# A change to a kernel

A Trainium2 kernel in Tile for eight cores. Each change is traced through the code before it is run; then its result is given, and at the end why.

## The inputs

From the reference program:

~~~python
kernel_name = 'mk_xattn_seq_d2_seqx_r4_41b850'
~~~

The reference program's inputs, by name, type and shape, before any split over the cores:

~~~text
x: bfloat16 [8, 512, 256]
ctx_1024: bfloat16 [8, 1024, 256]
L0_xattn_W_qkv: bfloat16 [768, 256]
L0_xattn_b_qkv: bfloat16 [768]
L0_xattn_W_o: bfloat16 [256, 256]
L0_xattn_b_o: bfloat16 [256]
L0_xattn_ln_gamma: bfloat16 [256]
L0_xattn_ln_beta: bfloat16 [256]
L1_xattn_Wq: bfloat16 [256, 256]
L1_xattn_bq: bfloat16 [256]
L1_xattn_Wk: bfloat16 [256, 256]
L1_xattn_bk: bfloat16 [256]
L1_xattn_Wv: bfloat16 [256, 256]
L1_xattn_bv: bfloat16 [256]
L1_xattn_Wo: bfloat16 [256, 256]
L1_xattn_bo: bfloat16 [256]
L1_xattn_ln_gamma: bfloat16 [256]
L1_xattn_ln_beta: bfloat16 [256]
~~~

## The kernel

This version passes the check below.

~~~python
import concourse.bass as bass
from concourse import mybir
BF = mybir.dt.bfloat16
F32 = mybir.dt.float32
I32 = mybir.dt.int32
ALU = mybir.AluOpType
ACTF = mybir.ActivationFunctionType
AX = mybir.AxisListType
ET = mybir.EngineType
ALL8 = ("core_a", "core_b", "hbm")
GROUPS = [list(range(8))]
LO, HI, FAR = 1e-25, 1e30, (4 * 70.0) ** 2
def input_shard_spec():
    return {"x": (ALL8, None, None), "ctx_1024": (ALL8, None, None)}
def kernel(tc, ins, outs):
    from contextlib import ExitStack
    import struct
    from concourse.libnrt import PhysicalAddress, get_dma_mask_from_physical, logical_to_physical_core_id
    nc = tc.nc
    P = 128
    NQT, NKT, QB = 4, 8, 256
    two_ones = struct.unpack("<f", struct.pack("<I", 0x3F803F80))[0]
    V, A, G, T, S = nc.vector, nc.scalar, nc.gpsimd, nc.tensor, nc.sync
    with ExitStack() as es:
        const = es.enter_context(tc.tile_pool(name="const", bufs=1))
        work = es.enter_context(tc.tile_pool(name="work", bufs=2))
        pp = es.enter_context(tc.tile_pool(name="pp", bufs=7))
        es.enter_context(tc.manual_schedule(engines={ET.PE, ET.Activation, ET.DVE, ET.SP}))
        ct = lambda shape, dt, name: const.tile(shape, dt, name=name)
        wt = lambda shape, dt, name, bufs=None: work.tile(shape, dt, name=name, tag=name, bufs=bufs)
        wqk = [ct([P, 2, 256], BF, f"wqk{i}") for i in range(2)]
        wq0, wk0 = ([w[:, i, :] for w in wqk] for i in range(2))
        wv0 = ct([P, 2, 256], BF, "wv0")
        w3 = ins["L0_xattn_W_qkv"]
        ctx = [ct([P, n, 256], BF, f"ctx{i}") for i, n in enumerate((2, 2, 4))]
        csrc = ins["ctx_1024"][0, :, :].rearrange("(p t) c -> p t c", p=P)
        xs = [ct([P, 2, 256], BF, f"xs{i}") for i in range(2)]
        xsrc = ins["x"][0, :, :].rearrange("(p t) c -> p t c", p=P)
        bqkv = ins["L0_xattn_b_qkv"]
        csplit = lambda ap: ap.rearrange("(c p) -> c p", p=P)
        brow0 = ct([6, P], BF, "brow0")
        zero = ct([P, 512], BF, "zero")
        V.memset(zero[:].bitcast(F32), 0.0)
        A.preload_act_table_set("natural_log_exp_and_others")
        qksrc = w3[0:512, :].rearrange("(t h p) c -> h p t c", t=2, p=P)
        S.dma_start(out=ctx[0][:], in_=csrc[:, 0:2, :])
        S.dma_start(out=wqk[0][:], in_=qksrc[0])
        S.dma_start(out=xs[0][:], in_=xsrc[:, 0:2, :])
        S.dma_start(out=brow0[:], in_=csplit(bqkv[:]))
        S.dma_start(out=ctx[1][:], in_=csrc[:, 2:4, :])
        S.dma_start(out=ctx[2][:], in_=csrc[:, 4:8, :])
        S.dma_start(out=wqk[1][:], in_=qksrc[1])
        S.dma_start(out=wv0[:], in_=w3[512:768, :].rearrange("(t p) c -> p t c", p=P))
        S.dma_start(out=xs[1][:], in_=xsrc[:, 2:4, :])
        u32 = lambda ap: ap.bitcast(F32)
        ident = ct([P, P], BF, "ident")
        G.memset(u32(ident[:]), two_ones)
        G.affine_select(out=ident[:], in_=ident[:], compare_op=ALU.is_equal, fill=0.0, base=0,
                        pattern=[[-1, P]], channel_multiplier=1)
        wqT = [ct([P, 2, 2, 2, 4, 2, 16], BF, f"wqT{l}") for l in range(2)]
        V.memset(u32(wqT[0][:].rearrange("p c a e j f d -> p (c a e j f d)")), 0.0)
        vaug = [[ct([P, 2, 16, 32], BF, f"vaug{l}_{k}") for k in range(NKT // 2)] for l in range(2)]
        for k in range(NKT // 2):
            G.memset(u32(vaug[0][k][:].rearrange("p k h e -> p (k h) e"))[:, :, 8:16], two_ones)
        brow1 = ct([10, P], BF, "brow1")
        for k, n in enumerate(("bq", "bk", "ln_gamma", "ln_beta", "bv")):
            G.dma_start(out=brow1[2 * k:2 * k + 2, :], in_=csplit(ins["L1_xattn_" + n][:]))
        wo = [ct([P, 2, 256], BF, f"wo{l}") for l in range(2)]
        S.dma_start(out=wo[0][:], in_=ins["L0_xattn_W_o"][:, :].rearrange("(t p) c -> p t c", p=P))
        w1 = {"Wo": wo[1]}
        for n in ("Wk", "Wv", "Wq"):
            w1[n] = ct([P, 2, 256], BF, "w1" + n)
        for n in ("Wk", "Wv", "Wq", "Wo"):
            S.dma_start(out=w1[n][:], in_=ins["L1_xattn_" + n][:, :].rearrange("(t p) c -> p t c", p=P))
        bc = {}
        for n, key in (("bo0", "L0_xattn_b_o"), ("g0", "L0_xattn_ln_gamma"), ("b0", "L0_xattn_ln_beta"), ("bo1", "L1_xattn_bo")):
            bc[n] = ct([P, 256], BF, "bc_" + n)
            (G if n == "bo1" else S).dma_start(out=bc[n][:], in_=ins[key][:].partition_broadcast(P))
        ones = ct([P, P], F32, "ones")
        G.memset(ones[:], 1.0)
        G.memset(u32(wqT[1][:].rearrange("p c a e j f d -> p (c a e j f d)")), 0.0)
        wop = [ct([P, 2, 4, 4, 32], BF, f"wop{l}") for l in range(2)]
        for l in range(2):
            G.memset(u32(wop[l][:].rearrange("p o g j e -> p (o g j e)")), 0.0)
        for k in range(NKT // 2):
            G.memset(u32(vaug[1][k][:].rearrange("p k h e -> p (k h) e"))[:, :, 8:16], two_ones)
        bT0 = ct([P, 6], F32, "bT0")
        bT1 = ct([P, 10], F32, "bT1")
        qb = [ct([P, 2, 2], F32, f"qb{l}") for l in range(2)]
        emask = ct([P, 2], F32, "emask")
        def bias_cols(l, alloc=None):
            src, n, dst = ((brow0, 6, bT0), (brow1, 10, bT1))[l]
            ps = (alloc or mtile)(n, BF)
            T.transpose(ps[:], src[:], ident[0:n, 0:n])
            V.tensor_copy(dst[:], ps[:])
            V.tensor_tensor(qb[l][:], dst[:, 0:2].unsqueeze(2).to_broadcast([P, 2, 2]),
                            emask[:].unsqueeze(1).to_broadcast([P, 2, 2]), ALU.mult)
        def copy(out, in_, eng):
            A.copy(out, in_) if eng is A else eng.tensor_copy(out, in_)
        ctxT = [ct([P, 2, 512], BF, f"ctxT{i}") for i in range(2)]
        xT = [ct([P, 2, QB], BF, f"xT{i}") for i in range(2)]
        kT = [[ct([P, 1024], BF, f"kT{l}_{a}") for a in range(2)] for l in range(2)]
        qT = [[[ct([P, 2, QB], BF, f"qT{l}_{b}_{a}") for a in range(2)] for b in range(2)] for l in range(2)]
        turn, main = [0], {}
        def on(bank, n, dt):
            return (bank if dt == F32 else bank.bitcast(dt))[:, 0:n]
        def warm(n):
            for _ in range(n):
                T.matmul(main["misc"][(turn[0] + 1) % len(main["misc"])][:], ident[:], ctxT[0][:, 0, :], start=True, stop=True)
        def mtile(n, dt):
            turn[0] = (turn[0] + 1) % len(main["misc"])
            return on(main["misc"][turn[0]][:], n, dt)
        def bank(ap):
            return lambda n, dt: on(ap, n, dt)
        def t_ctx(i, eng, alloc=mtile):
            ps = alloc(512, BF)
            src, k0 = ctx[min(i, 2)], 2 * max(i - 2, 0)
            for c in range(2):
                for k in range(2):
                    T.transpose(ps[:, (2 * c + k) * P:(2 * c + k + 1) * P], src[:, k0 + k, c * P:(c + 1) * P], ident[:])
            copy(ctxT[i // 2][:, :, (i % 2) * 256:(i % 2 + 1) * 256], ps[:].rearrange("p (c k) -> p c k", c=2), eng)
        def t_x(i, eng, alloc=mtile):
            ps = alloc(512, BF)
            for c in range(2):
                for k in range(2):
                    T.transpose(ps[:, (2 * c + k) * P:(2 * c + k + 1) * P], xs[i][:, k, c * P:(c + 1) * P], ident[:])
            copy(xT[i][:].rearrange("p c q -> p (c q)"), ps[:], eng)
        def t_xh(i, k, eng, alloc):
            ps = alloc(256, BF)
            for c in range(2):
                T.transpose(ps[:, c * P:(c + 1) * P], xs[i][:, k, c * P:(c + 1) * P], ident[:])
            copy(xT[i][:, :, k * P:(k + 1) * P], ps[:].rearrange("p (c q) -> p c q", c=2), eng)
        def t_w(src, dst, eng, alloc=mtile):
            ps = alloc(512, BF)
            for c in range(2):
                for o in range(2):
                    T.transpose(ps[:, (2 * c + o) * P:(2 * c + o + 1) * P], src[:, o, c * P:(c + 1) * P], ident[:])
            copy(dst[:].rearrange("p c o -> p (c o)"), ps[:], eng)
        def t_wq(srcs, dst, engs, halves=(0, 1), alloc=mtile):
            n = len(halves)
            ps = alloc(256 * n, BF)
            for c in range(2):
                for k, o in enumerate(halves):
                    T.transpose(ps[:, (n * c + k) * P:(n * c + k + 1) * P], srcs[o][:, c * P:(c + 1) * P], ident[:])
            v = ps[:].rearrange("p (c n j e d) -> p c n j e d", c=2, n=n, j=4, e=2)
            for e in range(2):
                for k, o in enumerate(halves):
                    copy(dst[:, :, o, e, :, e, :], v[:, :, k, :, e, :], engs[e])
        def t_wh(src, dst, o, eng, alloc=mtile):
            ps = alloc(256, BF)
            for c in range(2):
                T.transpose(ps[:, c * P:(c + 1) * P], src[:, c * P:(c + 1) * P], ident[:])
            copy(dst[:, :, o * P:(o + 1) * P], ps[:].rearrange("p (c o) -> p c o", c=2), eng)
        def evac(out, ps, scale, b, eng):
            if eng is A:
                A.activation(out, ps, ACTF.Identity, bias=b, scale=(1.0 if scale is None else scale))
            elif scale is None:
                V.tensor_scalar(out, ps, b, None, ALU.add)
            else:
                V.tensor_scalar(out, ps, scale, b, ALU.mult, ALU.add)
        def proj_k(l, a, lo, n, w, scale, eng, alloc=mtile):
            ps = alloc(n, F32)
            h, r = lo // 512, lo % 512
            for c in range(2):
                T.matmul(ps[:], w[:, c, a * P:(a + 1) * P], ctxT[h][:, c, r:r + n], start=(c == 0), stop=(c == 1))
            evac(kT[l][a][:, lo:lo + n], ps[:], scale, (bT0, bT1)[l][:, 2 + a:3 + a], eng)
        def q_mm(l, a, e, srcT, ps, qs=slice(0, QB)):
            for c in range(2):
                T.matmul(ps, wqT[l][:, c, a, e].rearrange("p j f d -> p (j f d)"), srcT[:, c, qs], start=(c == 0), stop=(c == 1))
        def proj_q1(l, b, a, e, srcT, scale, eng, alloc=mtile, qs=slice(0, QB)):
            ps = alloc(qs.stop - qs.start, F32)
            q_mm(l, a, e, srcT, ps[:], qs)
            evac(qT[l][b][a][:, e, qs], ps[:], scale, qb[l][:, a, e:e + 1], eng)
        def proj_q(l, b, a, srcT, scale, alloc=mtile):
            ps = alloc(2 * QB, F32)
            for e in range(2):
                q_mm(l, a, e, srcT, ps[:, e * QB:(e + 1) * QB])
            v = ps[:].rearrange("p (e q) -> p e q", e=2)
            bias = qb[l][:, a, :].unsqueeze(2).to_broadcast([P, 2, QB])
            if scale is None:
                V.tensor_tensor(qT[l][b][a][:], v, bias, ALU.add)
            else:
                V.scalar_tensor_tensor(qT[l][b][a][:], v, scale, bias, ALU.mult, ALU.add)
        def proj_v(l, kp, w, scale, eng, alloc=mtile):
            ps = alloc(512, F32)
            for kk in range(2):
                kt = 2 * kp + kk
                for c in range(2):
                    T.matmul(ps[:, kk * 256:(kk + 1) * 256], ctxT[kt // 4][:, c, (kt % 4) * P:(kt % 4 + 1) * P], w[:, c, :], start=(c == 0), stop=(c == 1))
            o = vaug[l][kp][:, :, :, 0:16]
            v = ps[:].rearrange("p (k h d) -> p k h d", k=2, d=16)
            if scale is None:
                copy(o, v, eng)
            else:
                V.tensor_scalar(o, v, scale, None, ALU.mult)
        plain = [(g, kp) for g in range(4) for kp in range(4)]
        first = [(g, kp) for h in range(2) for g in range(2) for kp in (2 * h, 2 * h + 1)] + plain[8:]
        short = [(g, kp) for g in range(4) for kp in range(2)]
        pair = [(g, kp) for g in (0, 2) for kp in range(2)]
        blocks = {(0, 0): (0, 256, first), (0, 1): (256, 256, plain), (1, 0): (0, 256, plain), (1, 1): (256, 128, short), (1, 2): (384, 64, pair), (1, 3): (448, 64, pair)}
        units = [(l, b, g, kp, j) for (l, b), (_, _, order) in blocks.items() for g, kp in order for j in range(4)]
        pvord = list(range(0, 8)) + list(range(16, 24)) + list(range(8, 16)) + list(range(24, len(units)))
        steps, p0 = [], 0
        while p0 < len(units):
            n = min(2 if len(steps) % 2 else 3, len(units) - p0)
            steps.append(list(range(p0, p0 + n)))
            p0 += n
        onT, where = {}, {}
        def scores(s):
            st = main["st2"] if s % 2 else main["st3"]
            for kk in range(4):
                for i, u in enumerate(steps[s]):
                    l, b, g, kp, j = units[u]
                    q0, n, order = blocks[(l, b)]
                    w = 128 if order is pair else n
                    if kk * w < 512:
                        kt, q = kp * (512 // w) + kk, q0 % QB
                        src = qT[l][q0 // QB][g // 2][32 * j:32 * j + 32, :, q:q + n]
                        out = st[:, i, kk * w:(kk + 1) * w]
                        T.matmul(out.rearrange("p (e q) -> p e q", e=2) if order is pair else out,
                                 kT[l][g // 2][32 * j:32 * j + 32, kt * P:(kt + 1) * P],
                                 src if order is pair else src[:, g % 2, :], start=True, stop=True)
        def expo(s):
            n = len(steps[s])
            st = main["st2"] if s % 2 else main["st3"]
            pt = pp.tile([P, n, 512], BF, name=f"pt{s % 2}", tag=f"pt{s % 2}")
            A.activation(pt[:], st[:, 0:n], ACTF.Exp, scale=0.25)
            for i, u in enumerate(steps[s]):
                where[u] = (pt, i)
        ymid = ct([P, 256 + 20], BF, "ymid")
        stat = ymid[:, 256:272].rearrange("p (s k) -> p s k", s=2)
        G.memset(stat[:, 0, :], 0.0)
        G.memset(stat[:, 1, :], 1.0)
        blk = ct([P, P], BF, "blk")
        G.memset(u32(blk[:]), 0.0)
        for j in range(4):
            G.memset(blk[32 * j:32 * j + 32, 32 * j:32 * j + 32], 1.0)
        mk, mke = ct([P, 2], F32, "mk"), ct([P, 2, 2], BF, "mke")
        qsq = ct([P, 2, 2, P], BF, "qsq")
        qmax = ct([P, 4], F32, "qmax")
        def bound_k(a):
            V.tensor_reduce(mk[:, a:a + 1], kT[1][a][:], AX.X, ALU.max, apply_absolute_value=True)
            q = qT[1][1][a][:, :, P:2 * P]
            G.tensor_tensor(qsq[:, a], q, q, ALU.mult)
            if a == 1:
                V.tensor_tensor(mk[:], mk[:], mk[:], ALU.mult)
                V.tensor_tensor(mke[:], mk[:].unsqueeze(2).to_broadcast([P, 2, 2]), emask[:].unsqueeze(1).to_broadcast([P, 2, 2]), ALU.mult)
        def bound():
            ps = mtile(512, F32)
            T.matmul(ps[:], blk[:], qsq[:].rearrange("p a e q -> p (a e q)"), start=True, stop=True)
            V.tensor_reduce(qmax[:], ps[:].rearrange("p (g q) -> p g q", g=4), AX.X, ALU.max)
            ps = mtile(4, F32)
            T.matmul(ps[:], blk[:], mke[:].rearrange("p a e -> p (a e)"), start=True, stop=True)
            V.tensor_tensor(ymid[:, 272:276], ps[:], qmax[:], ALU.mult)
        def norm(n, dst, watch=True):
            k = n // 32
            t1, rec, t2 = (wt([P, k, m], d, f"{name}_{n}") for name, m, d in (("t1", 32, F32), ("rec", 1, F32), ("t2", 32, BF)))
            V.transpose(t1[:].rearrange("p b e -> p (b e)"), main["acc"][:, 0:n])
            V.reciprocal(rec[:], t1[:, :, 16:17])
            V.tensor_tensor(t2[:], t1[:], rec[:].to_broadcast([P, k, 32]), ALU.mult)
            V.transpose(dst, t2[:].rearrange("p b e -> p (b e)"))
            if watch:
                V.tensor_tensor(stat[:, 0, 0:k], stat[:, 0, 0:k], t1[:, :, 16], ALU.max)
                V.tensor_tensor(stat[:, 1, 0:k], stat[:, 1, 0:k], t1[:, :, 16], ALU.min)
        def norm_last(dst):
            t1, rec, t2 = ([ct([P, 2, m], d, f"{name}l{e}") for e in range(2)] for name, m, d in (("t1", 32, F32), ("rec", 1, F32), ("t2", 32, BF)))
            for e in range(2):
                V.transpose(t1[e][:].rearrange("p b e -> p (b e)"), (main["acc"], main["acc1"])[e][:, 0:64])
            for e in range(2):
                V.reciprocal(rec[e][:], t1[e][:, :, 16:17])
            for e in range(2):
                V.tensor_tensor(t2[e][:], t1[e][:], rec[e][:].to_broadcast([P, 2, 32]), ALU.mult)
            for e in range(2):
                V.transpose(dst[:, e, :], t2[e][:].rearrange("p b e -> p (b e)"))
        def pv_last(us):
            l, b, g, kp = units[us[0]][:4]
            n = blocks[(l, b)][1]
            def products(us, e):
                for kk in range(4):
                    for u in us:
                        j, (pt, i), kt = units[u][4], where[u], 4 * kp + kk
                        T.matmul((main["acc"], main["acc1"])[e][32 * j:32 * j + 32, 0:n],
                                 vaug[l][kt // 2][:, kt % 2, (g // 2) * 8 + 2 * j + e, :], pt[:, i, 128 * kk + n * e:128 * kk + n * (e + 1)],
                                 start=(kt == 0), stop=(kt == NKT - 1))
            for part in ([us] if kp == 0 else [us[:-1], us[-1:]]):
                for e in range(2):
                    products(part, e)
            if kp == 1:
                norm_last(onT[(l, b)][:, g:g + 2, :])
        def pv(us):
            if us[0] >= len(units) - 8:
                return pv_last(us)
            l, b, g, kp = units[us[0]][:4]
            n = blocks[(l, b)][1]
            if (l, b) not in onT:
                onT[(l, b)] = ct([P, 4, n], BF, f"onT{l}_{b}")
            order = blocks[(l, b)][2]
            w = 4 if order is pair else 512 // n
            def product(u, e, kk):
                kp, j = units[u][3:]
                pt, i = where[u]
                h, kt, c = (g // 2) * 8 + 2 * j + g % 2 + e, kp * w + kk, 512 // w * kk + n * e
                T.matmul(main["acc"][32 * j:32 * j + 32, n * e:n * (e + 1)], vaug[l][kt // 2][:, kt % 2, h, :], pt[:, i, c:c + n],
                         start=(kt == 0), stop=(kt == NKT - 1))
            for kk in range(w):
                for u in us:
                    product(u, 0, kk)
            if (kp + 1) * w == NKT:
                if order is pair:
                    for k, kk in [(k, kk) for k in range(2) for kk in range(w)]:
                        for u in us:
                            product(u - 4 * (1 - k), 1, kk)
                    norm(2 * n, onT[(l, b)][:, g:g + 2, :].rearrange("p g q -> p (g q)"), watch=False)
                elif units[us[-1]][4] == 3:
                    norm(n, onT[(l, b)][:, g, :])
        def out_proj(o, w, t, rows=(0, P)):
            lo, hi = rows
            ps = mtile(256, F32)
            for g in range(4):
                T.matmul(ps[lo:hi], o[:, g, t * P:t * P + hi - lo], w[:, g, :], start=(g == 0), stop=(g == 3))
            return ps
        woT = [ct([P, 4, 256], BF, f"woT{l}") for l in range(2)]
        woTp = [ct([P, 2, 256], BF, f"woTp{l}") for l in range(2)]
        bof = [ct([P, 256], F32, f"bof{l}") for l in range(2)]
        def wo_pad(l, src):
            for o in range(2):
                for a in range(2):
                    G.tensor_copy(wop[l][:, o, 2 * a:2 * a + 2, :, 0:16].rearrange("p e j d -> p j e d"),
                                  src[:, o, a * P:(a + 1) * P].rearrange("p (j e d) -> p j e d", e=2, d=16))
        def t_wo(l, eng):
            ps = mtile(1024, BF)
            for g in range(4):
                for o in range(2):
                    T.transpose(ps[:, (2 * g + o) * P:(2 * g + o + 1) * P], wop[l][:, o, g].rearrange("p j e -> p (j e)"), ident[:])
            copy(woT[l][:].rearrange("p g o -> p (g o)"), ps[:], eng)
        bvl = [ct([P, 2, P], BF, f"bvl{l}") for l in range(2)]
        def bv_lhs(l):
            for c in range(2):
                V.tensor_copy(bvl[l][:, c, :], (bT0[:, 4 + c:5 + c], bT1[:, 8 + c:9 + c])[l].to_broadcast([P, P]))
        def bo_fold(l, scale, bcast):
            ps = mtile(256, F32)
            for c in range(2):
                T.matmul(ps[:], bvl[l][:, c, :], woTp[l][:, c, :], start=(c == 0), stop=(c == 1))
            if scale is None:
                V.tensor_tensor(bof[l][:], ps[:], bcast[:], ALU.add)
            else:
                V.scalar_tensor_tensor(bof[l][:], ps[:], scale, bcast[:], ALU.mult, ALU.add)
        xb0 = [ct([P, 2, 256], F32, f"xb0_{b}") for b in range(2)]
        xb1 = [ct([P, 2, 256], F32, f"xb1_{b}") for b in range(2)]
        gam, tern = {}, {}
        QN = ("Wk", "Wv", "Wq", "Wo")
        part, gm = ct([P, 4], F32, "part"), ct([P, 4], F32, "gm")
        thr = ct([P, 2, 4], F32, "thr")
        def quant_sum(i):
            V.tensor_reduce(part[:, i:i + 1], w1[QN[i]][:].rearrange("p t c -> p (t c)"), AX.X, ALU.add, apply_absolute_value=True)
        def quant_thr():
            ps = mtile(4, F32)
            T.matmul(ps[:], ones[:], part[:], start=True, stop=True)
            V.tensor_scalar(gm[:], ps[:], 1.0 / 65536, None, ALU.mult)
            V.tensor_scalar(thr[:, 0, :], gm[:], 1e-5, 0.5, ALU.add, ALU.mult)
            V.tensor_scalar(thr[:, 1, :], gm[:], 1e-5, -0.5, ALU.add, ALU.mult)
            for i, n in enumerate(QN):
                gam[n] = gm[:, i:i + 1]
        def quant(i):
            n = QN[i]
            lt = wt([P, 2, 256], BF, "lt")
            V.tensor_scalar(lt[:], w1[n][:], thr[:, 1, i:i + 1], None, ALU.is_lt)
            tr = ct([P, 2, 256], BF, "tern" + n)
            fl = lambda t: t[:].rearrange("p t c -> p (t c)")
            V.scalar_tensor_tensor(fl(tr), fl(w1[n]), thr[:, 0, i:i + 1], fl(lt), ALU.is_gt, ALU.subtract)
            tern[n] = tr
        mhalf = ct([P, 2, 1], F32, "mhalf")
        G.memset(mhalf[:], -0.5)
        def rstd(var, name):
            v, r = wt([P, 2, 1], F32, name + "v"), wt([P, 2, 1], F32, name)
            G.tensor_scalar(v[:], var, 1e-5, None, ALU.add)
            G.tensor_tensor(r[:], v[:], mhalf[:], ALU.pow)
            return r
        mid = {}
        def mid0(b, tt):
            if tt == 0:
                mid[b] = wt([P, 2, 256], F32, "z"), wt([P, 2, 2], F32, "mv")
            z, mv = mid[b]
            ps = out_proj(onT[(0, b)], woT[0], tt)
            V.tensor_tensor(z[:, tt, :], ps[:], xb0[b][:, tt, :], ALU.add)
            st = wt([P, 6], F32, "st6")
            V.bn_stats(st[:], z[:, tt, :])
            V.bn_aggr(mv[:, tt, :], st[:])
        def mid1(b):
            z, mv = mid[b]
            r0 = rstd(mv[:, :, 1:2], "r0")
            mid[b] = z, mv, r0, wt([P, 2, 256], F32, "x1"), wt([P, 2, 2], F32, "mv1")
        def mid1x(b, tt):
            z, mv, r0, x1, mv1 = mid[b]
            V.tensor_scalar(x1[:, tt, :], z[:, tt, :], mv[:, tt, 0:1], r0[:, tt, :], ALU.subtract, ALU.mult)
            G.tensor_tensor(x1[:, tt, :], x1[:, tt, :], bc["g0"][:], ALU.mult)
            G.tensor_tensor(x1[:, tt, :], x1[:, tt, :], bc["b0"][:], ALU.add)
        def mid1s(b, tt):
            z, mv, r0, x1, mv1 = mid[b]
            st = wt([P, 6], F32, "st7")
            V.bn_stats(st[:], x1[:, tt, :])
            V.bn_aggr(mv1[:, tt, :], st[:])
        def mid1n(b):
            z, mv, r0, x1, mv1 = mid[b]
            for tt in range(2):
                G.tensor_tensor(xb1[b][:, tt, :], x1[:, tt, :], bof[1][:], ALU.add)
            r1 = rstd(mv1[:, :, 1:2], "r1")
            xn = wt([P, 2, 256], BF, "xn")
            for tt in range(2):
                V.tensor_scalar(xn[:, tt, :], x1[:, tt, :], mv1[:, tt, 0:1], r1[:, tt, :], ALU.subtract, ALU.mult)
            mid[b] = xn
        def mid2(b):
            xn = mid[b]
            xnT = wt([P, 2, QB], BF, "xnT")
            ps = mtile(2 * QB, BF)
            for c in range(2):
                for tt in range(2):
                    T.transpose(ps[:, (2 * c + tt) * P:(2 * c + tt + 1) * P], xn[:, tt, c * P:(c + 1) * P], ident[:])
            for c in range(2):
                V.tensor_scalar(xnT[:, c, :], ps[:, c * QB:(c + 1) * QB], bT1[:, 4 + c:5 + c], bT1[:, 6 + c:7 + c], ALU.mult, ALU.add)
            mid[b] = xnT
        outv = outs[0][:, :, :].rearrange("r (p t) c -> p r t c", p=P)
        def finish(b):
            q0, n, _ = blocks[(1, b)]
            nt, t0 = -(-n // P), q0 // P
            rows = slice(q0 % P, q0 % P + min(n, P))
            y = ymid if b == 1 else ct([P, nt * 256], BF, f"y{b}")
            for tt in range(nt):
                out_y(onT[(1, b)], tt, t0 + tt, y[:, tt * 256:(tt + 1) * 256], rows)
            every = ct([P, 8, nt * 256 + (20 if b == 1 else 0)], BF, f"every{b}")
            gather(every[rows], y[rows])
            S.dma_start(out=outv[rows, :, t0:t0 + nt, :], in_=every[rows, :, 0:nt * 256].rearrange("p r (t c) -> p r t c", c=256))
            return every
        wide = [slice(64 * h, 64 * h + 64) for h in range(2)]
        xbw = ct([P, P], F32, "xbw")
        def widen_xb():
            for h in range(2):
                S.dma_start(out=xbw[wide[h]], in_=xb1[1][wide[1], 1, h * P:(h + 1) * P])
        def finish_last():
            ps, y, o = mtile(P, F32), ct([P, P], BF, "ylast"), onT[(1, 3)]
            for g in range(4):
                for h in range(2):
                    T.matmul(ps[wide[h]], o[:, g, :], woT[1][:, g, h * P:(h + 1) * P], start=(g == 0), stop=(g == 3))
            V.scalar_tensor_tensor(y[:], ps[:], gam["Wo"], xbw[:], ALU.mult, ALU.add)
            to_first(y)
            for i, v in enumerate(last):
                S.dma_start(out=outv[wide[1], 4 * i:4 * i + 4, 3, :], in_=v[wide[1]])
        def out_y(o, tt, t, dst, rows=slice(0, P)):
            ps = out_proj(o, woT[1], tt, (rows.start, rows.stop))
            V.scalar_tensor_tensor(dst[rows], ps[rows], gam["Wo"][rows], xb1[t // 2][rows, t % 2, :], ALU.mult, ALU.add)
        last = [ct([P, 4, 256], BF, f"last{i}") for i in range(2)]
        for h in last:
            G.memset(u32(h[:].rearrange("p r c -> p (r c)")), 0.0)
        def to_first(y):
            with tc.collective(replica_groups=GROUPS, shared_outs=[v[wide[1]] for v in last], sems=2, stream="last") as cc:
                for arm in tc.SwitchCoreId([ET.Pool]):
                    chip = arm.logical - arm.logical % 8
                    phys = [logical_to_physical_core_id(chip + r, arm.node_id_4) for r in range(8)]
                    masks = [get_dma_mask_from_physical(p, phys[0]) for p in phys]
                    to = PhysicalAddress.from_phys(phys[0], node_id=arm.node_id_4)
                    r = arm.logical % 8
                    for h in range(2):
                        cc.remote_dma(last[r // 4][wide[1], r % 4, h * P:(h + 1) * P], y[wide[h]], remote_sem=cc.sems[r // 4],
                                      pid=to.pnc, routing_id=to.rid, dma_engine_mask=masks[r])
                    if r == 0:
                        for i, v in enumerate(last):
                            cc.wait_inc(cc.sems[i], sum(2 * m.bit_count() for m in masks[4 * i:4 * i + 4]), acquire=[v[wide[1]]])
        def gather(every, y):
            with tc.collective(replica_groups=GROUPS, shared_outs=[every], sems=1) as cc:
                (recv,) = cc.sems
                cc.remote_dma_broadcast_einops(every, y, remote_sem=recv, repeat="R p f -> S p R f")
                cc.wait_inc(recv, 16, acquire=[every])
        def in_range(every):
            hi, lo, far, cnt = (ct([P, 1], d, n) for d, n in ((F32, "hi"), (F32, "lo"), (F32, "far"), (I32, "cnt")))
            V.tensor_reduce(hi[:], every[:, :, 256:264], AX.XY, ALU.max)
            V.tensor_reduce(lo[:], every[:, :, 264:272], AX.XY, ALU.min)
            V.tensor_reduce(far[:], every[:, :, 272:276], AX.XY, ALU.max)
            V.tensor_scalar(hi[:], hi[:], HI, None, ALU.is_le)
            V.scalar_tensor_tensor(lo[:], lo[:], LO, hi[:], ALU.is_ge, ALU.mult)
            V.scalar_tensor_tensor(lo[:], far[:], FAR, lo[:], ALU.is_le, ALU.mult)
            return lo, cnt
        def count(lo, cnt):
            ps = mtile(1, F32)
            T.matmul(ps[:], ones[:], lo[:], start=True, stop=True)
            V.tensor_copy(cnt[:], ps[:])
        def exact_attention(l, t, dst):
            sc = main["st2"]
            for g in range(4):
                for j in range(4):
                    a, e, h = g // 2, g % 2, (g // 2) * 8 + 2 * j + g % 2
                    for kh in range(2):
                        T.matmul(sc[:, kh, :], qT[l][t // 2][a][32 * j:32 * j + 32, e, (t % 2) * P:(t % 2 + 1) * P],
                                 kT[l][a][32 * j:32 * j + 32, kh * 512:(kh + 1) * 512], start=True, stop=True)
                    m = wt([P, 1], F32, "xm")
                    V.tensor_reduce(m[:], sc[:].rearrange("p a k -> p (a k)"), AX.X, ALU.max)
                    V.tensor_scalar(m[:], m[:], -0.25, None, ALU.mult)
                    pr = wt([P, 1024], BF, "xp", 1)
                    A.activation(pr[:], sc[:].rearrange("p a k -> p (a k)"), ACTF.Exp, bias=m[:], scale=0.25)
                    ps = mtile(1024, BF)
                    for kt in range(NKT):
                        T.transpose(ps[:, kt * P:(kt + 1) * P], pr[:, kt * P:(kt + 1) * P], ident[:])
                    pt = wt([P, 1024], BF, "xt", 1)
                    V.tensor_copy(pt[:], ps[:])
                    for kt in range(NKT):
                        T.matmul(main["acc"][32 * j:32 * j + 32, 0:P], vaug[l][kt // 2][:, kt % 2, h, :], pt[:, kt * P:(kt + 1) * P],
                                 start=(kt == 0), stop=(kt == NKT - 1))
                norm(P, dst[:, g, :], watch=False)
        def exact():
            for b in range(2):
                o = wt([P, 4, QB], BF, "xo")
                for tt in range(2):
                    exact_attention(0, 2 * b + tt, o[:, :, tt * P:(tt + 1) * P])
                onT[(0, b)] = o
                mid0(b, 0)
                mid0(b, 1)
                mid1(b)
                for f in (mid1x, mid1s):
                    for tt in range(2):
                        f(b, tt)
                mid1n(b)
                mid2(b)
                for a in range(2):
                    proj_q(1, b, a, mid[b], gam["Wq"])
            y = ct([P, NQT * 256], BF, "xy")
            for t in range(NQT):
                o = wt([P, 4, P], BF, "xo1")
                exact_attention(1, t, o)
                out_y(o, 0, t, y[:, t * 256:(t + 1) * 256])
            every = ct([P, 8, NQT * 256], BF, "xevery")
            gather(every[:], y[:])
            S.dma_start(out=outv, in_=every[:].rearrange("p r (t c) -> p r t c", c=256))
        wkT = [ct([P, 2, 256], BF, f"wkT{l}") for l in range(2)]
        wvT = [ct([P, 2, 256], BF, f"wvT{l}") for l in range(2)]
        V.tensor_reduce(emask[:], ident[:].rearrange("p (j e d) -> p e j d", j=4, e=2), AX.XY, ALU.add)
        halves = slice(0, P), slice(P, QB)
        with tc.tile_pool(name="pro", bufs=1, space=bass.MemoryType.PSUM) as pro:
            pb = [pro.tile([P, 512], F32, name=f"pb{i}") for i in range(8)]
            on_ = lambda i: bank(pb[i][:])
            for n in (512, 512, 512, 512, 128):
                T.matmul(pb[6][:, 0:n], zero[:, 0:P], zero[:, 0:n], start=True, stop=True)
            t_ctx(0, V, on_(0))
            t_wh(wk0[0], wkT[0], 0, A, on_(1))
            t_wq(wq0, wqT[0], [A, A], (0,), on_(5))
            t_xh(0, 0, V, on_(2))
            t_xh(0, 1, A, on_(7))
            bias_cols(0, on_(6))
            proj_k(0, 0, 0, 256, wkT[0], None, V, on_(3))
            proj_q1(0, 0, 0, 0, xT[0], None, A, on_(4), halves[0])
            proj_q1(0, 0, 0, 0, xT[0], None, V, on_(1), halves[1])
            t_ctx(1, V, on_(5))
        psum = es.enter_context(tc.tile_pool(name="psum", bufs=1, space=bass.MemoryType.PSUM, reuse_waits="tile"))
        main["st3"] = psum.tile([P, 3, 512], F32, name="st3")
        main["st2"] = psum.tile([P, 2, 512], F32, name="st2")
        main["acc"] = psum.tile([P, 512], F32, name="accb")
        main["misc"] = [psum.tile([P, 512], F32, name=f"misc{i}") for i in range(2)]
        turn[0] = 1
        pt0 = pp.tile([P, 3, 512], BF, name="pt0", tag="pt0")
        where.update({u: (pt0, u) for u in range(3)})
        def start(st, us, qs):
            for kt in range(2):
                for u in us:
                    T.matmul(st[:, u, kt * QB + qs.start:kt * QB + qs.stop], kT[0][0][32 * u:32 * u + 32, kt * P:(kt + 1) * P],
                             qT[0][0][0][32 * u:32 * u + 32, 0, qs], start=True, stop=True)
        def start_exp(st, us, qs):
            v, o = (t[:, us, :].rearrange("p u (k q) -> p u k q", q=QB)[:, :, :, qs] for t in (st, pt0))
            A.activation(o, v, ACTF.Exp, scale=0.25)
        start(main["st2"], range(2), halves[0])
        start_exp(main["st2"], slice(0, 2), halves[0])
        start(main["st3"], range(2), halves[1])
        start(main["st3"], range(2, 3), slice(0, QB))
        start_exp(main["st3"], slice(0, 2), halves[1])
        start_exp(main["st3"], slice(2, 3), slice(0, QB))
        proj_k(0, 0, 256, 256, wkT[0], None, V)
        scores(1)
        proj_q1(0, 0, 0, 1, xT[0], None, V)
        F = lambda f, *a: (lambda: f(*a))
        v0 = lambda kp: F(proj_v, 0, kp, wvT[0], None, V)
        k0 = lambda a, h: F(proj_k, 0, a, 512 * h, 512, wkT[0], None, V)
        q0 = lambda b, a: F(proj_q, 0, b, a, xT[b], None)
        k1 = lambda a, h: (lambda: proj_k(1, a, 512 * h, 512, wkT[1], gam["Wk"], V))
        v1 = lambda kp: (lambda: proj_v(1, kp, wvT[1], gam["Wv"], V))
        q1 = lambda b, a: (lambda: proj_q(1, b, a, mid[b], gam["Wq"]))
        pvq = [pvord[i:i + 4] for i in range(0, len(pvord), 4)]
        def pv_next():
            if pvq and all(u in where for u in pvq[0]):
                us = pvq.pop(0)
                pv(us)
                return not pvq or units[pvq[0][0]][:3] != units[us[0]][:3]
        def backlog():
            n = 0
            while n < len(pvq) and all(u in where for u in pvq[n]):
                n += 1
            return n
        def xb():
            bo_fold(0, None, bc["bo0"])
            for t in range(NQT):
                G.tensor_tensor(xb0[t // 2][:, t % 2, :], xs[t // 2][:, t % 2, :], bof[0][:], ALU.add)
        wo_pad(0, wo[0])
        bg = {}
        def at(m, *fs):
            bg.setdefault(m, []).extend(fs)
        def sums(*ks):
            for k in ks:
                quant_sum(k)
        def bo1():
            t_w(tern["Wo"], woTp[1], V)
            bo_fold(1, gam["Wo"][:], bc["bo1"])
        tw = lambda n, dst: (lambda: t_w(tern[n], dst, V))
        at(0, F(t_ctx, 2, V), F(t_ctx, 3, V))
        at(1, k0(0, 1))
        at(2, F(t_w, wv0, wvT[0], V), F(t_wh, wk0[1], wkT[0], 1, V))
        at(4, F(t_wq, wq0, wqT[0], [V, V], (1,)))
        at(3, v0(0))
        at(4, v0(1))
        at(5, k0(1, 0))
        at(6, v0(2))
        at(7, q0(0, 1))
        at(8, v0(3))
        at(11, k0(1, 1))
        at(13, F(t_x, 1, V), F(bias_cols, 1), F(bv_lhs, 0))
        at(15, q0(1, 0))
        at(17, q0(1, 1))
        at(19, F(t_w, wo[0], woTp[0], V), F(sums, 0))
        at(21, F(t_wo, 0, V), F(sums, 1))
        at(23, xb, F(sums, 2, 3), F(bv_lhs, 1))
        at(25, quant_thr)
        at(26, F(quant, 0))
        at(29, tw("Wk", wkT[1]), F(quant, 1))
        at(31, F(mid0, 0, 0))
        at(33, F(mid0, 0, 1), F(mid1, 0))
        at(34, tw("Wv", wvT[1]), F(quant, 3), lambda: wo_pad(1, tern["Wo"]))
        at(35, k1(0, 0), F(mid1x, 0, 0), F(mid1x, 0, 1))
        at(36, F(quant, 2))
        at(37, tw("Wo", woTp[1]), v1(0))
        at(39, lambda: bo_fold(1, gam["Wo"], bc["bo1"]), F(mid1s, 0, 0), F(mid1s, 0, 1))
        at(41, lambda: t_wq([tern["Wq"][:, o, :] for o in range(2)], wqT[1], [V, V]), F(mid1n, 0))
        at(43, k1(0, 1))
        at(45, F(mid2, 0))
        at(47, q1(0, 0))
        at(49, v1(1))
        at(51, v1(2))
        at(53, v1(3))
        at(55, F(mid0, 1, 0))
        at(56, F(mid0, 1, 1), F(mid1, 1))
        at(57, k1(1, 0), F(mid1x, 1, 0), F(mid1x, 1, 1))
        at(59, q1(0, 1))
        at(61, k1(1, 1), F(mid1s, 1, 0), F(mid1s, 1, 1))
        at(63, F(mid1n, 1))
        at(65, F(t_wo, 1, V))
        at(67, widen_xb, F(mid2, 1))
        at(69, q1(1, 0))
        at(71, q1(1, 1))
        at(81, F(finish, 0))
        at(75, F(bound_k, 0))
        at(77, F(bound_k, 1))
        at(83, bound)
        at(93, lambda: got.append(finish(1)))
        at(97, F(finish, 2))
        at(97, lambda: got.append(in_range(got[0])))
        at(98, lambda: main.update(acc1=main["misc"].pop()))
        at(99, lambda: count(*got[1]))
        got = []
        ns = len(steps)
        weight = {13: 1, 19: 1, 23: 1, 29: 1, 35: 2, 37: 3, 39: 1, 41: 1, 45: 1, 67: 1, 95: 1}
        for s in (15, 17, 21, 31, 33, 43, 47, 49, 51, 53, 55, 57, 59, 61, 65, 69, 71, 81, 93, 97):
            weight[s] = 2
        for s in range(ns):
            if s:
                expo(s)
            if s + 2 < ns:
                scores(s + 2)
            if 12 <= s < 98 and s % 2 == 1:
                warm(max(0, 2 - weight.get(s, 0)))
            if 89 <= s < 96 and s % 2 == 0:
                warm(1)
            ended = s >= 8 and (s % 2 == 0 or s >= 96) and pv_next()
            if s >= 8 and backlog() >= 2 and not ended:
                pv_next()
            while s >= 92 and backlog():
                pv_next()
            warm({99: 3, 100: 1}.get(s, 0))
            for f in bg.get(s, []):
                f()
        good = nc.values_load(got[1][1][0:1, 0:1], min_val=0, max_val=P)
        while pvq:
            pv_next()
        finish_last()
        with tc.If(good < P):
            exact()
~~~

## The check

Each version is built for the chip and then run in the instruction-level simulator with its race detector on. The run must end, and the outputs must be finite and agree with the reference within bounds. A version can fail by a data race, a semaphore race, a deadlock, NaN or inf, wrong values, a read of memory that it has not written, or a refusal by the build. The simulator fills memory that was never written with NaN and refuses most reads of bytes that still belong to an earlier tile. Tile gives a tile its slot at its first write; tiles of one tag take their slots in the order in which the code first writes them, while other ready work may be reordered; a deadlock over slots is found when the kernel is built.

## Change 1, to the kernel above

~~~diff
--- before.py
+++ after.py
@@ -194,12 +194,12 @@
             else:
                 V.tensor_scalar(o, v, scale, None, ALU.mult)
         plain = [(g, kp) for g in range(4) for kp in range(4)]
-        first = [(g, kp) for h in range(2) for g in range(2) for kp in (2 * h, 2 * h + 1)] + plain[8:]
+        first = [(g, kp) for kp in range(2) for g in range(2)] + [(g, kp) for g in range(2) for kp in (2, 3)] + plain[8:]
         short = [(g, kp) for g in range(4) for kp in range(2)]
         pair = [(g, kp) for g in (0, 2) for kp in range(2)]
         blocks = {(0, 0): (0, 256, first), (0, 1): (256, 256, plain), (1, 0): (0, 256, plain), (1, 1): (256, 128, short), (1, 2): (384, 64, pair), (1, 3): (448, 64, pair)}
         units = [(l, b, g, kp, j) for (l, b), (_, _, order) in blocks.items() for g, kp in order for j in range(4)]
-        pvord = list(range(0, 8)) + list(range(16, 24)) + list(range(8, 16)) + list(range(24, len(units)))
+        pvord = [u for g in range(2) for u in range(32) if units[u][2] == g] + list(range(32, len(units)))
         steps, p0 = [], 0
         while p0 < len(units):
             n = min(2 if len(steps) % 2 else 3, len(units) - p0)
@@ -544,10 +544,10 @@
             t_xh(0, 0, V, on_(2))
             t_xh(0, 1, A, on_(7))
             bias_cols(0, on_(6))
-            proj_k(0, 0, 0, 256, wkT[0], None, V, on_(3))
+            proj_k(0, 0, 0, P, wkT[0], None, V, on_(3))
             proj_q1(0, 0, 0, 0, xT[0], None, A, on_(4), halves[0])
-            proj_q1(0, 0, 0, 0, xT[0], None, V, on_(1), halves[1])
-            t_ctx(1, V, on_(5))
+            proj_k(0, 0, P, P, wkT[0], None, V, on_(0))
+            proj_q1(0, 0, 0, 0, xT[0], None, A, on_(1), halves[1])
         psum = es.enter_context(tc.tile_pool(name="psum", bufs=1, space=bass.MemoryType.PSUM, reuse_waits="tile"))
         main["st3"] = psum.tile([P, 3, 512], F32, name="st3")
         main["st2"] = psum.tile([P, 2, 512], F32, name="st2")
@@ -556,23 +556,24 @@
         turn[0] = 1
         pt0 = pp.tile([P, 3, 512], BF, name="pt0", tag="pt0")
         where.update({u: (pt0, u) for u in range(3)})
-        def start(st, us, qs):
-            for kt in range(2):
-                for u in us:
-                    T.matmul(st[:, u, kt * QB + qs.start:kt * QB + qs.stop], kT[0][0][32 * u:32 * u + 32, kt * P:(kt + 1) * P],
-                             qT[0][0][0][32 * u:32 * u + 32, 0, qs], start=True, stop=True)
-        def start_exp(st, us, qs):
-            v, o = (t[:, us, :].rearrange("p u (k q) -> p u k q", q=QB)[:, :, :, qs] for t in (st, pt0))
-            A.activation(o, v, ACTF.Exp, scale=0.25)
-        start(main["st2"], range(2), halves[0])
-        start_exp(main["st2"], slice(0, 2), halves[0])
-        start(main["st3"], range(2), halves[1])
-        start(main["st3"], range(2, 3), slice(0, QB))
-        start_exp(main["st3"], slice(0, 2), halves[1])
-        start_exp(main["st3"], slice(2, 3), slice(0, QB))
+        def start(dst, kt, h):
+            for u in range(3):
+                T.matmul(dst(u), kT[0][0][32 * u:32 * u + 32, kt * P:(kt + 1) * P], qT[0][0][0][32 * u:32 * u + 32, 0, halves[h]], start=True, stop=True)
+        def start_exp(src, lo, hi):
+            A.activation(pt0[:, :, lo:hi], src, ACTF.Exp, scale=0.25)
+        by_unit = lambda ap: ap[:, 0:3 * P].rearrange("p (u q) -> p u q", u=3)
+        s1, s3 = by_unit(main["st2"][:, 0, :]), by_unit(main["acc"][:])
+        start(lambda u: s1[:, u, :], 0, 0)
+        start_exp(s1, 0, P)
+        proj_q1(0, 0, 0, 1, xT[0], None, V)
+        start(lambda u: main["st3"][:, u, 2 * P:3 * P], 1, 0)
+        start(lambda u: main["st3"][:, u, P:2 * P], 0, 1)
+        start_exp(main["st3"][:, :, P:3 * P], P, 3 * P)
+        start(lambda u: s3[:, u, :], 1, 1)
+        start_exp(s3, 3 * P, 4 * P)
+        scores(1)
+        t_ctx(1, V)
         proj_k(0, 0, 256, 256, wkT[0], None, V)
-        scores(1)
-        proj_q1(0, 0, 0, 1, xT[0], None, V)
         F = lambda f, *a: (lambda: f(*a))
         v0 = lambda kp: F(proj_v, 0, kp, wvT[0], None, V)
         k0 = lambda a, h: F(proj_k, 0, a, 512 * h, 512, wkT[0], None, V)
~~~

### Trace

1. The diff, hunk by hunk.
   - `first` becomes (0,0),(1,0),(0,1),(1,1),(0,2),(0,3),(1,2),(1,3), then g=2 and 3 as before. This renumbers units 0-31.
   - `pvord` takes the g=0 units below 32, then the g=1 units, then 32 and up. It touches `acc`, `vaug[0]` and the `pt0`/`pt1` tags.
   - In the prologue, `proj_k` of 256 columns splits into two of 128, on `pb[3]` and `pb[0]`. The second half of `proj_q1` moves its evacuation from V to A. `t_ctx(1, ...)` leaves the prologue.
   - `start`/`start_exp` are rewritten. They use bank 0 of `st2`, columns 128:384 of each `st3` bank, and the `acc` bank, and they fill `pt0`.
   - `proj_q1(0,0,0,1)` moves ahead of `scores(1)`. `t_ctx(1, V)` and `proj_k(0,0,256,256)` move behind it.

2. Unit numbering. Units 0-3 are g0 kp0, 4-7 g1 kp0, 8-11 g0 kp1, 12-15 g1 kp1, 16-19 g0 kp2, 20-23 g0 kp3, 24-27 g1 kp2 and 28-31 g1 kp3. `pvord` in fours is [0-3],[8-11],[16-19],[20-23], then [4-7],[12-15],[24-27],[28-31]. Each g therefore sees kp 0,1,2,3 with no other g between, so `start=(kt == 0)` opens and `stop=(kt == NKT - 1)` closes one sum in `acc` at a time. `norm` fires at kp=3, since (3+1)*2 equals 8. The order is sound.

3. Does the changed order starve a `pt` tag of its 7 slots? Steps are 0: 0-2, 1: 3-4, 2: 5-7, 3: 8-9, 4: 10-12, and so on; step 8 is 20-22. At s=8 `pv_next` takes [0-3], the backlog is then 2, and [8-11] goes too. s=9 takes [16-19], s=10 takes [20-23] and ends, s=11 takes [4-7], s=12 takes [12-15] and [24-27], and s=14 takes [28-31].
   The eighth `pt0` tile is step 14, and step 0's tile was last read at s=8. The eighth `pt1` tile is step 15; step 3's tile (8,9) was last read at s=8 and step 1's (3,4) at s=11. Step 16 follows step 2's release at s=11. No cycle appears.

4. Are `vaug` and `kT` written in time? `v0(3)` runs at the end of s=8, while kp3 is first read at s=10; `v0(0)`, `v0(1)` and `v0(2)` run at 3, 4 and 6. `scores(1)` covers unit 3 (g0) and unit 4 (g1) with kt 0 and 1, so it needs `kT` columns 0:256 and the e=1 half of `qT`. Both precede it. `scores(2)`, units 5-7, needs the same. `scores(3)`, units 8 and 9, is issued at s=1 and needs columns 256:512, which `proj_k(0, 0, 256, 256, ...)` writes before the loop. Unit 16 is in step 6, issued at s=4, after `k0(0, 1)` at s=1. These reads close.

5. Prologue operands. `proj_k(0, 0, P, P, ...)` reads `ctxT[0][:, c, 128:256]`, which `t_ctx(0, ...)` wrote along with 0:128. `wkT[0]` columns 0:128 come from `t_wh(..., 0, ...)`. Its bank, `pb[0]`, was read by V in `t_ctx(0)`; that is a tracked access to the same tile. `pb[1]` is likewise reused after A's copy in `t_wh`. The A evacuation is `ACTF.Identity` with a [P,1] bias, already used for the first half. Later `t_ctx(1, V)` takes `misc` through `mtile` and writes `ctxT[0]` columns 256:512 before `proj_k` reads them.

6. Does `pt0` get the layout that `pv` reads? `product` uses columns 256*kk, 256 wide. The pieces are kt0/half0 at 0:128, kt0/half1 at 128:256, kt1/half0 at 256:384 and kt1/half1 at 384:512. The calls `start(...,0,0)`, `(0,1)` into P:2P, `(1,0)` into 2P:3P and `(1,1)` give exactly these. Values and coverage agree, and each exp reads only columns just written.

7. PSUM banks of the new `start`. The loop is `for u in range(3): T.matmul(dst(u), kT[0][0][32 * u:32 * u + 32, ...`. The operands start at partitions 0, 32 and 64, so the matmuls have K=32 and sit in three different row tiles. Each writes 128 partitions, that is, all four quadrants.
   In the `st3` calls, `dst(u)` is `main["st3"][:, u, ...]`. One u spans 512 fp32, or 2048 bytes, which is one bank, so each row tile has its own.

8. For the first call, `s1 = by_unit(main["st2"][:, 0, :])`, and u selects columns 0:128, 128:256 and 256:384. That is 1536 bytes, inside a single 2 KiB bank. The three matmuls are consecutive on TensorE with no instruction of another engine and no wait between them. The `s3` call does the same in the one bank of `acc`.
   Does anything separate them? The Trainium skill's PSUM page says different row tiles may not access the same PSUM bank at the same time, that software must synchronise them, and that two such writes in one bank × quadrant raise a collision at 4 or more fp32 columns. Here there are 128. The TensorE page describes matmuls in distinct row groups as concurrent, starting about 4 ns apart. Their in-order start and end does not keep them apart in time.

9. Could Tile insert the wait? Its same-bank serialisation is for two engines; two TensorE instructions get queue order only, and the stated exception is precisely two row tiles in one bank. Both new groups fall in that exception.

10. Did the earlier code already do this? The old `start` wrote `st[:, u, ...]`, one bank per u. `scores` writes `st[:, i, ...]`, and the units of a step have distinct j and distinct i; a later kk revisits a bank from the same row tile. `exact_attention` changes j in one bank only after `V.tensor_reduce` and the exp have read it. `pv` uses K=128 with column tiles, which may share a bank. So the two packed groups are new in kind.

11. The remaining reuses. `scores(1)` overwrites `st2` after the exp of `s1`. `pv` first writes `acc` at s=8, long after the exp of `s3`. Both are tracked write-after-read pairs. The exps are ScalarE reads of whole tiles that TensorE wrote earlier, hence ordered.

12. Weighing. Order, layout, slots and first writes all hold, so wrong values, an unwritten read and deadlock are unlikely. The fault met first is `start(lambda u: s1[:, u, :], 0, 0)`: three row tiles writing one PSUM bank with nothing between them, repeated for `s3`. It lies in the straight-line prologue on every schedule. The forecast is a PSUM bank conflict reported as a race; what remains open is whether the simulator's detector covers row tiles on disjoint columns.

Verdict before the run: it fails with a data race (chance of passing: 30 in 100).

### Result

The version failed with a data race.

~~~text
concourse.bass_interp.WorkerRaceCondition: Worker process crashed during simulation: 1 (exit code 1), 2 (exit code 1), 3 (exit code 1), 4 (exit code 1), 5 (exit code 1), 6 (exit code 1), 7 (exit code 1), 8 (exit code 1)
Worker 1 raised bass_rust.PsumBankConflict: PSUM bank conflict (core 0): PE WRITE(st2_294) and the earlier PE WRITE(st2_294) both use PSUM bank 3, partitions 0-31, and nothing orders them: the earlier instruction is PE instruction #54 and engine PE is only synchronized with PE instructions through #44. PSUM collision: two Tensor Engine matmuls from different row tiles (stationary operands at SBUF partitions 0 and 32, tiling mode 32x128) write the same PSUM bank quadrant (partitions 0-127 and 0-127) without ordering. The PE array runs different row tiles of one tiling mode concurrently; on trn2 [cut]
Prior Instruction I-299 :  PE Matmult wait:S[Activation_88]>=5 out=[dt.float32@st2_294_set:[[1024, 128], [1, 128]]] in=[dt.bfloat16@qT0_0_0_192_set:[[512, 32], [1, 128]], dt.bfloat16@kT0_0_188_set:[[1024, 32], [1, 128]]] start_tensor_calc=True stop_tensor_calc=True tile_size=(32, 128) tile_position=(0, 0) ldweights=False  layer=timed_kernel
Current Instruction I-300 :  PE Matmult out=[dt.float32@st2_294_set+128:[[1024, 128], [1, 128]]] in=[dt.bfloat16@qT0_0_0_192_set+16384:[[512, 32], [1, 128]], dt.bfloat16@kT0_0_188_set+32768:[[1024, 32], [1, 128]]] start_tensor_calc=True stop_tensor_calc=True tile_size=(32, 128) tile_position=(32, 0) ldweights=False  layer=timed_kernel
Prior Instruction Traceback:
File "kernel.py", line 566, in kernel
start(lambda u: s1[:, u, :], 0, 0)
File "kernel.py", line 561, in start
T.matmul(dst(u), kT[0][0][32 * u:32 * u + 32, kt * P:(kt + 1) * P], qT[0][0][0][32 * u:32 * u + 32, 0, halves[h]], start=True, stop=True)
~~~

## Trying a fix

Step 8 found this: I-299 and I-300 are units 0 and 1 of the `s1` call, row tiles at partitions 0 and 32, in `st2`'s bank 3. `s3` repeats it in `acc`. Each row tile needs its own bank; two of `st2` and one of `acc` suffice.

~~~diff
--- before.py
+++ after.py
@@ -560,16 +560,19 @@
             for u in range(3):
                 T.matmul(dst(u), kT[0][0][32 * u:32 * u + 32, kt * P:(kt + 1) * P], qT[0][0][0][32 * u:32 * u + 32, 0, halves[h]], start=True, stop=True)
-        def start_exp(src, lo, hi):
-            A.activation(pt0[:, :, lo:hi], src, ACTF.Exp, scale=0.25)
-        by_unit = lambda ap: ap[:, 0:3 * P].rearrange("p (u q) -> p u q", u=3)
-        s1, s3 = by_unit(main["st2"][:, 0, :]), by_unit(main["acc"][:])
-        start(lambda u: s1[:, u, :], 0, 0)
-        start_exp(s1, 0, P)
+        def start_exp(src, lo, hi, us=slice(0, 3)):
+            A.activation(pt0[:, us, lo:hi], src, ACTF.Exp, scale=0.25)
+        def aside(u):
+            return main["st2"][:, u, 0:P] if u < 2 else main["acc"][:, 0:P]
+        def aside_exp(lo, hi):
+            start_exp(main["st2"][:, 0:2, 0:P], lo, hi, slice(0, 2))
+            start_exp(main["acc"][:, 0:P].unsqueeze(1), lo, hi, slice(2, 3))
+        start(aside, 0, 0)
+        aside_exp(0, P)
         proj_q1(0, 0, 0, 1, xT[0], None, V)
         start(lambda u: main["st3"][:, u, 2 * P:3 * P], 1, 0)
         start(lambda u: main["st3"][:, u, P:2 * P], 0, 1)
         start_exp(main["st3"][:, :, P:3 * P], P, 3 * P)
-        start(lambda u: s3[:, u, :], 1, 1)
-        start_exp(s3, 3 * P, 4 * P)
+        start(aside, 1, 1)
+        aside_exp(3 * P, 4 * P)
         scores(1)
         t_ctx(1, V)
~~~

Units 0, 1 and 2 now write three different banks in every `start` call, and a bank is revisited only by its own row tile or after an exp that read it. `scores(1)` changes the row tile in `st2` behind the last exp. The same `pt0` columns are filled, no tile is added, and `acc` is free until step 8. The new risks are the earlier first write of `acc` and a fault in the changed order that the first conflict hid. Chance of passing: 82 in 100.

The patched version passed the check.

The run confirms that, with a bank for each unit, the check raises no conflict and the changed order of units passes too; the patched version was not run on a chip. The patch cures the fault in both packed groups. It gives up the single exp over three units for these groups, and `scores(1)` now waits for the second exp of `st2`. The two `start(aside, ...)` calls were tested together.

## Why change 1 failed

The deciding rule is the Trainium skill's, on its PSUM page: different row tiles must not write one bank at once, and software has to order them. Before the change, `st[:, u, ...]` gave every unit its own bank. A chip would meet the fault too, with error 1004 measured for such writes at four or more fp32 columns (this kernel not run on a chip).

The trace in hindsight. The forecast was right. Steps 8 and 9 decided it. The doubt left in step 12, whether the detector covers row tiles on disjoint columns, is settled: it does. The `s3` group in `acc` was named as a second instance; the failing run stopped before it, and the patched version puts only unit 2 into `acc`. Step 1 says that the new `first` renumbers units 0-31, which is false: only units 4-11 change, where g0 kp1 and g1 kp0 trade places; the numbers in step 2 are right. Step 11 calls the exps reads of whole tiles, which is false: they read slices, columns 0:384 of one `st2` bank, 128:384 of each `st3` bank and 0:384 of `acc`. The ordering that it concludes still holds.

To carry over. When small matmul outputs are packed together to save exps or banks, list each matmul's stationary start partition and tiling mode beside its PSUM bank: matmuls of one tiling mode from different row tiles, such as K=32 slices at partitions 0 and 32, whose outputs share a 32-partition quadrant need different banks, or a wait or an explicit drain between them, even on disjoint columns.
